# Reordering the VectorE work of the last mixing iteration: rank slots, output tiles, softmax normalisation and transpose

A Trainium2 kernel in raw Bass, reviewed for correctness before it was run.

## The reference

~~~python
import numpy as np
import jax
import jax.numpy as jnp
def _softmax(x, axis=-1):
    return jax.nn.softmax(x, axis=axis)
def _gelu(x):
    return jax.nn.gelu(x, approximate=True)
def _silu(x):
    return jax.nn.silu(x)
def _sigmoid(x):
    return jax.nn.sigmoid(x)
def _layernorm(x, axis=-1, eps=1e-05):
    m = jnp.mean(x, axis=axis, keepdims=True)
    v = jnp.var(x, axis=axis, keepdims=True)
    return (x - m) / jnp.sqrt(v + eps)
def _scatter_add(tgt, idx, src, axis=0):
    return tgt.at[idx].add(src)
def _segment_sum(src, seg, n):
    return jax.ops.segment_sum(src, seg, n)
kernel_name = 'mk_decoder_preln_d1_seqx_r4_682b52'
def setup_inputs(seed: int=0):
    np.random.seed(seed)
    _w = jnp.asarray
    def _rec_inputs():
        import jax
        import jax.numpy as jnp
        _rk = jax.random.key(seed)
        x = -0.0002928 + 1 * jax.random.normal(jax.random.fold_in(_rk, 1), (8, 512, 256), jnp.float32)
        _lenS = 512 - jax.random.randint(jax.random.fold_in(_rk, 7), (8,), 0, max(1, 512 // 4) + 1, jnp.int32)
        _lenS2 = 64 - jax.random.randint(jax.random.fold_in(_rk, 8), (8,), 0, max(1, 64 // 4) + 1, jnp.int32)
        _ctx_1024P = jax.random.normal(jax.random.fold_in(_rk, 11), (8, 16, 256), jnp.float32)
        _ctx_1024c = jax.random.dirichlet(jax.random.fold_in(_rk, 511), 0.3 * jnp.ones((16,), jnp.float32), (8, 64))
        _ctx_1024t = jnp.einsum('bsk,bkd->bsd', _ctx_1024c, _ctx_1024P)
        _ctx_1024t = _ctx_1024t * jax.lax.rsqrt(jnp.mean(jnp.square(_ctx_1024t)) + 1e-12) * 0.953939
        ctx_1024 = -1.39393e-06 + 0.999914 * (_ctx_1024t + 0.3 * jax.random.normal(jax.random.fold_in(_rk, 611), (8, 64, 256), jnp.float32))
        _validS = jnp.arange(512)[None, :] < _lenS[:, None]
        _validS2 = jnp.arange(64)[None, :] < _lenS2[:, None]
        _causal = jnp.tril(jnp.ones((512, 512), dtype=bool))
        mask_BxSxS2_if1 = jnp.where(jnp.ones((8, 512, 64), dtype=bool), 1, 0).astype(jnp.int32)
        return (x, ctx_1024, mask_BxSxS2_if1)
    x, ctx_1024, mask_BxSxS2_if1 = _rec_inputs()
    def _L0_attn_setup():
        import jax, jax.numpy as jnp
        import numpy as np
        D_MODEL = 256
        N_HEADS = 16
        HEAD_DIM = D_MODEL // N_HEADS
        WINDOW = 128
        PREFIX = 16
        B = 2
        S = 1024
        def _windowed_global_attention(q, k, v):
            Bb, H, S_, Dh = q.shape
            W, P = (WINDOW, PREFIX)
            C = S_ // W
            scale = 1.0 / np.sqrt(Dh).astype(np.float32)
            qc = q.reshape(Bb, H, C, W, Dh)
            kp = jnp.pad(k, ((0, 0), (0, 0), (W, 0), (0, 0)))
            vp = jnp.pad(v, ((0, 0), (0, 0), (W, 0), (0, 0)))
            tail_idx = jnp.arange(C)[:, None] * W + jnp.arange(2 * W)[None, :]
            kt = kp[:, :, tail_idx, :]
            vt = vp[:, :, tail_idx, :]
            kg = k[:, :, :P, :]
            vg = v[:, :, :P, :]
            sg = jnp.einsum('bhcqd,bhkd->bhcqk', qc, kg) * scale
            st = jnp.einsum('bhcqd,bhckd->bhcqk', qc, kt) * scale
            q_pos = jnp.arange(C)[:, None] * W + jnp.arange(W)[None, :]
            kt_pos = jnp.arange(C)[:, None] * W - W + jnp.arange(2 * W)[None, :]
            mg = jnp.arange(P)[None, None, :] <= q_pos[:, :, None]
            diff = q_pos[:, :, None] - kt_pos[:, None, :]
            mt = (diff >= 0) & (diff < W) & (kt_pos[:, None, :] >= P)
            neg = jnp.asarray(-1000000000.0, sg.dtype)
            scores = jnp.concatenate([jnp.where(mg[None, None], sg, neg), jnp.where(mt[None, None], st, neg)], axis=-1)
            attn = jax.nn.softmax(scores, axis=-1)
            vcat = jnp.concatenate([jnp.broadcast_to(vg[:, :, None], (Bb, H, C, P, Dh)), vt], axis=3)
            out = jnp.einsum('bhcqk,bhckd->bhcqd', attn, vcat)
            return out.reshape(Bb, H, S_, Dh)
        key = jax.random.key(seed)
        k1, k2, k3 = jax.random.split(key, 3)
        x = jax.random.normal(k1, (B, S, D_MODEL), dtype=jnp.float32)
        w_qkv = jax.random.normal(k2, (3 * D_MODEL, D_MODEL), dtype=jnp.float32) * 0.02
        w_out = jax.random.normal(k3, (D_MODEL, D_MODEL), dtype=jnp.float32) * 0.02
        return {'x': x, 'w_qkv': w_qkv, 'w_out': w_out}
    _L0_attn_all = _L0_attn_setup()
    _L0_attn_in = {k: v for k, v in _L0_attn_all.items() if k in ('w_qkv', 'w_out')}
    del _L0_attn_all
    def _L0_xattn_setup():
        import jax, jax.numpy as jnp
        import numpy as np
        HIDDEN = 256
        HEADS = 16
        D_K = HIDDEN // HEADS
        B, S = (2, 512)
        def _split_heads(x):
            b, s, _ = x.shape
            return x.reshape(b, s, HEADS, D_K).transpose(0, 2, 1, 3)
        key = jax.random.key(seed)
        ks = jax.random.split(key, 12)
        sc = 1.0 / np.sqrt(HIDDEN)
        return {'q': jax.random.normal(ks[0], (B, S, HIDDEN), jnp.float32), 'k': jax.random.normal(ks[1], (B, S, HIDDEN), jnp.float32), 'v': jax.random.normal(ks[2], (B, S, HIDDEN), jnp.float32), 'mask': jnp.ones((B, S, S), jnp.int32), 'Wq': jax.random.normal(ks[3], (HIDDEN, HIDDEN), jnp.float32) * sc, 'bq': jnp.zeros((HIDDEN,), jnp.float32), 'Wk': jax.random.normal(ks[4], (HIDDEN, HIDDEN), jnp.float32) * sc, 'bk': jnp.zeros((HIDDEN,), jnp.float32), 'Wv': jax.random.normal(ks[5], (HIDDEN, HIDDEN), jnp.float32) * sc, 'bv': jnp.zeros((HIDDEN,), jnp.float32), 'Wo': jax.random.normal(ks[6], (HIDDEN, HIDDEN), jnp.float32) * sc, 'bo': jnp.zeros((HIDDEN,), jnp.float32)}
    _L0_xattn_all = _L0_xattn_setup()
    _L0_xattn_in = {k: v for k, v in _L0_xattn_all.items() if k in ('Wq', 'bq', 'Wk', 'bk', 'Wv', 'bv', 'Wo', 'bo')}
    del _L0_xattn_all
    def _L0_ffn_setup():
        import jax, jax.numpy as jnp
        import numpy as np
        D = 256
        H = 4
        DF = 1024
        E = 8
        EPS = 1e-05
        def _layer_norm(x, g, b):
            mu = jnp.mean(x, axis=-1, keepdims=True)
            var = jnp.mean(jnp.square(x - mu), axis=-1, keepdims=True)
            return (x - mu) * jax.lax.rsqrt(var + EPS) * g + b
        def _mha(x, Wqkv, bqkv, Wo, bo):
            S, B, _ = x.shape
            hd = D // H
            qkv = x @ Wqkv.T + bqkv
            q, k, v = jnp.split(qkv, 3, axis=-1)
            to_heads = lambda t: t.reshape(S, B, H, hd).transpose(1, 2, 0, 3)
            q, k, v = (to_heads(q), to_heads(k), to_heads(v))
            scores = jnp.einsum('bhqd,bhkd->bhqk', q, k) * (1.0 / np.sqrt(hd))
            att = jax.nn.softmax(scores, axis=-1)
            o = jnp.einsum('bhqk,bhkd->bhqd', att, v)
            o = o.transpose(2, 0, 1, 3).reshape(S, B, D)
            return o @ Wo.T + bo
        def _moe(x, Wg, W1, b1, W2, b2):
            S, B, _ = x.shape
            xf = x.reshape(S * B, D)
            logits = xf @ Wg.T
            idx = jnp.argmax(logits, axis=-1)
            out = jnp.zeros_like(xf)
            for e in range(E):
                m = (idx == e)[:, None].astype(xf.dtype)
                h = jax.nn.relu(xf @ W1[e] + b1[e])
                out = out + m * (h @ W2[e] + b2[e])
            return out.reshape(S, B, D)
        key = jax.random.key(seed)
        ks = jax.random.split(key, 16)
        S, B = (128, 8)
        s = lambda k, shape, fan: jax.random.normal(k, shape, jnp.float32) * (1.0 / np.sqrt(fan))
        return {'x': jax.random.normal(ks[0], (S, B, D), jnp.float32), 'Wqkv': s(ks[1], (3 * D, D), D), 'bqkv': jnp.zeros((3 * D,), jnp.float32), 'Wo': s(ks[2], (D, D), D), 'bo': jnp.zeros((D,), jnp.float32), 'g1': jnp.ones((D,), jnp.float32), 'be1': jnp.zeros((D,), jnp.float32), 'g2': jnp.ones((D,), jnp.float32), 'be2': jnp.zeros((D,), jnp.float32), 'Wg': s(ks[3], (E, D), D), 'W1': s(ks[4], (E, D, DF), D), 'b1': jnp.zeros((E, DF), jnp.float32), 'W2': s(ks[5], (E, DF, D), DF), 'b2': jnp.zeros((E, D), jnp.float32)}
    _L0_ffn_all = _L0_ffn_setup()
    _L0_ffn_in = {k: v for k, v in _L0_ffn_all.items() if k in ('Wqkv', 'bqkv', 'Wo', 'bo', 'g1', 'be1', 'g2', 'be2', 'Wg', 'W1', 'b1', 'W2', 'b2')}
    del _L0_ffn_all
    return {'x': x, 'ctx_1024': ctx_1024, 'mask_BxSxS2_if1': mask_BxSxS2_if1, 'L0_attn_w_qkv': _L0_attn_in['w_qkv'], 'L0_attn_w_out': _L0_attn_in['w_out'], 'L0_xattn_Wq': _L0_xattn_in['Wq'], 'L0_xattn_bq': _L0_xattn_in['bq'], 'L0_xattn_Wk': _L0_xattn_in['Wk'], 'L0_xattn_bk': _L0_xattn_in['bk'], 'L0_xattn_Wv': _L0_xattn_in['Wv'], 'L0_xattn_bv': _L0_xattn_in['bv'], 'L0_xattn_Wo': _L0_xattn_in['Wo'], 'L0_xattn_bo': _L0_xattn_in['bo'], 'L0_ffn_Wqkv': _L0_ffn_in['Wqkv'], 'L0_ffn_bqkv': _L0_ffn_in['bqkv'], 'L0_ffn_Wo': _L0_ffn_in['Wo'], 'L0_ffn_bo': _L0_ffn_in['bo'], 'L0_ffn_g1': _L0_ffn_in['g1'], 'L0_ffn_be1': _L0_ffn_in['be1'], 'L0_ffn_g2': _L0_ffn_in['g2'], 'L0_ffn_be2': _L0_ffn_in['be2'], 'L0_ffn_Wg': _L0_ffn_in['Wg'], 'L0_ffn_W1': _L0_ffn_in['W1'], 'L0_ffn_b1': _L0_ffn_in['b1'], 'L0_ffn_W2': _L0_ffn_in['W2'], 'L0_ffn_b2': _L0_ffn_in['b2']}
def reference(x, ctx_1024, mask_BxSxS2_if1, L0_attn_w_qkv, L0_attn_w_out, L0_xattn_Wq, L0_xattn_bq, L0_xattn_Wk, L0_xattn_bk, L0_xattn_Wv, L0_xattn_bv, L0_xattn_Wo, L0_xattn_bo, L0_ffn_Wqkv, L0_ffn_bqkv, L0_ffn_Wo, L0_ffn_bo, L0_ffn_g1, L0_ffn_be1, L0_ffn_g2, L0_ffn_be2, L0_ffn_Wg, L0_ffn_W1, L0_ffn_b1, L0_ffn_W2, L0_ffn_b2):
    import jax
    import jax.numpy as jnp
    def _L0_attn_ref(x, w_qkv, w_out):
        import jax, jax.numpy as jnp
        import numpy as np
        D_MODEL = 256
        N_HEADS = 16
        HEAD_DIM = D_MODEL // N_HEADS
        WINDOW = 128
        PREFIX = 16
        B = 2
        S = 1024
        def _windowed_global_attention(q, k, v):
            Bb, H, S_, Dh = q.shape
            W, P = (WINDOW, PREFIX)
            C = S_ // W
            scale = 1.0 / np.sqrt(Dh).astype(np.float32)
            qc = q.reshape(Bb, H, C, W, Dh)
            kp = jnp.pad(k, ((0, 0), (0, 0), (W, 0), (0, 0)))
            vp = jnp.pad(v, ((0, 0), (0, 0), (W, 0), (0, 0)))
            tail_idx = jnp.arange(C)[:, None] * W + jnp.arange(2 * W)[None, :]
            kt = kp[:, :, tail_idx, :]
            vt = vp[:, :, tail_idx, :]
            kg = k[:, :, :P, :]
            vg = v[:, :, :P, :]
            sg = jnp.einsum('bhcqd,bhkd->bhcqk', qc, kg) * scale
            st = jnp.einsum('bhcqd,bhckd->bhcqk', qc, kt) * scale
            q_pos = jnp.arange(C)[:, None] * W + jnp.arange(W)[None, :]
            kt_pos = jnp.arange(C)[:, None] * W - W + jnp.arange(2 * W)[None, :]
            mg = jnp.arange(P)[None, None, :] <= q_pos[:, :, None]
            diff = q_pos[:, :, None] - kt_pos[:, None, :]
            mt = (diff >= 0) & (diff < W) & (kt_pos[:, None, :] >= P)
            neg = jnp.asarray(-1000000000.0, sg.dtype)
            scores = jnp.concatenate([jnp.where(mg[None, None], sg, neg), jnp.where(mt[None, None], st, neg)], axis=-1)
            attn = jax.nn.softmax(scores, axis=-1)
            vcat = jnp.concatenate([jnp.broadcast_to(vg[:, :, None], (Bb, H, C, P, Dh)), vt], axis=3)
            out = jnp.einsum('bhcqk,bhckd->bhcqd', attn, vcat)
            return out.reshape(Bb, H, S_, Dh)
        Bb, S_, Dm = x.shape
        qkv = x @ w_qkv.T
        q, k, v = jnp.split(qkv, 3, axis=-1)
        def heads(t):
            return t.reshape(Bb, S_, N_HEADS, HEAD_DIM).transpose(0, 2, 1, 3)
        q, k, v = (heads(q), heads(k), heads(v))
        o = _windowed_global_attention(q, k, v)
        o = o.transpose(0, 2, 1, 3).reshape(Bb, S_, Dm)
        return o @ w_out.T
    def _L0_xattn_ref(q, k, v, mask, Wq, bq, Wk, bk, Wv, bv, Wo, bo):
        import jax, jax.numpy as jnp
        import numpy as np
        HIDDEN = 256
        HEADS = 16
        D_K = HIDDEN // HEADS
        B, S = (2, 512)
        def _split_heads(x):
            b, s, _ = x.shape
            return x.reshape(b, s, HEADS, D_K).transpose(0, 2, 1, 3)
        qh = _split_heads(q @ Wq.T + bq)
        kh = _split_heads(k @ Wk.T + bk)
        vh = _split_heads(v @ Wv.T + bv)
        scores = jnp.einsum('bhqd,bhkd->bhqk', qh, kh) / np.sqrt(D_K).astype(np.float32)
        scores = jnp.where(mask[:, None, :, :] == 0, jnp.float32(-1000000000.0), scores)
        probs = jax.nn.softmax(scores, axis=-1)
        ctx = jnp.einsum('bhqk,bhkd->bhqd', probs, vh)
        concat = ctx.transpose(0, 2, 1, 3).reshape(q.shape[0], -1, HIDDEN)
        return concat @ Wo.T + bo
    def _L0_ffn_ref(x, Wqkv, bqkv, Wo, bo, g1, be1, g2, be2, Wg, W1, b1, W2, b2):
        import jax, jax.numpy as jnp
        import numpy as np
        D = 256
        H = 4
        DF = 1024
        E = 8
        EPS = 1e-05
        def _layer_norm(x, g, b):
            mu = jnp.mean(x, axis=-1, keepdims=True)
            var = jnp.mean(jnp.square(x - mu), axis=-1, keepdims=True)
            return (x - mu) * jax.lax.rsqrt(var + EPS) * g + b
        def _mha(x, Wqkv, bqkv, Wo, bo):
            S, B, _ = x.shape
            hd = D // H
            qkv = x @ Wqkv.T + bqkv
            q, k, v = jnp.split(qkv, 3, axis=-1)
            to_heads = lambda t: t.reshape(S, B, H, hd).transpose(1, 2, 0, 3)
            q, k, v = (to_heads(q), to_heads(k), to_heads(v))
            scores = jnp.einsum('bhqd,bhkd->bhqk', q, k) * (1.0 / np.sqrt(hd))
            att = jax.nn.softmax(scores, axis=-1)
            o = jnp.einsum('bhqk,bhkd->bhqd', att, v)
            o = o.transpose(2, 0, 1, 3).reshape(S, B, D)
            return o @ Wo.T + bo
        def _moe(x, Wg, W1, b1, W2, b2):
            S, B, _ = x.shape
            xf = x.reshape(S * B, D)
            logits = xf @ Wg.T
            idx = jnp.argmax(logits, axis=-1)
            out = jnp.zeros_like(xf)
            for e in range(E):
                m = (idx == e)[:, None].astype(xf.dtype)
                h = jax.nn.relu(xf @ W1[e] + b1[e])
                out = out + m * (h @ W2[e] + b2[e])
            return out.reshape(S, B, D)
        y = _layer_norm(x + _mha(x, Wqkv, bqkv, Wo, bo), g1, be1)
        z = _layer_norm(y + _moe(y, Wg, W1, b1, W2, b2), g2, be2)
        return z
    x = x + _L0_attn_ref(_layernorm(x, axis=-1), L0_attn_w_qkv, L0_attn_w_out)
    x = x + _L0_xattn_ref(_layernorm(x, axis=-1), ctx_1024, ctx_1024, mask_BxSxS2_if1, L0_xattn_Wq, L0_xattn_bq, L0_xattn_Wk, L0_xattn_bk, L0_xattn_Wv, L0_xattn_bv, L0_xattn_Wo, L0_xattn_bo)
    x = x + _L0_ffn_ref(_layernorm(x, axis=-1), L0_ffn_Wqkv, L0_ffn_bqkv, L0_ffn_Wo, L0_ffn_bo, L0_ffn_g1, L0_ffn_be1, L0_ffn_g2, L0_ffn_be2, L0_ffn_Wg, L0_ffn_W1, L0_ffn_b1, L0_ffn_W2, L0_ffn_b2)
    return x
_drawn_inputs = setup_inputs
def setup_inputs(seed=0):
    import zlib
    import numpy as np
    out = dict(_drawn_inputs(seed))
    spreads = {'L0_xattn_bq': (0.0, 0.1),
     'L0_xattn_bk': (0.0, 0.8),
     'L0_xattn_bv': (0.0, 0.1),
     'L0_xattn_bo': (0.0, 0.1),
     'L0_ffn_bqkv': (0.0, 0.1),
     'L0_ffn_bo': (0.0, 0.1),
     'L0_ffn_g1': (1.0, 0.2),
     'L0_ffn_be1': (0.0, 0.1),
     'L0_ffn_g2': (1.0, 0.2),
     'L0_ffn_be2': (0.0, 0.1),
     'L0_ffn_b1': (0.0, 0.277),
     'L0_ffn_b2': (0.0, 0.1)}
    factors = {}
    for name, (base, spread) in spreads.items():
        noise = np.random.default_rng([zlib.crc32(name.encode()), seed]).standard_normal(out[name].shape)
        drawn = base * np.exp(spread * noise) if base else spread * noise
        out[name] = jnp.asarray(drawn.astype(out[name].dtype))
    for name, factor in factors.items():
        out[name] = (out[name] * factor).astype(out[name].dtype)
    return out
~~~

## The kernel before

This version passed the check below.

Parts that the change does not touch are left out, as marked.

~~~python
from contextlib import ExitStack
from dataclasses import dataclass
from itertools import islice
import concourse.bass as bass
from concourse import mybir
F32 = mybir.dt.float32
BF16 = mybir.dt.bfloat16
I32 = mybir.dt.int32
U32 = mybir.dt.uint32
ALU = mybir.AluOpType
ACT = mybir.ActivationFunctionType
AX = mybir.AxisListType
P = 128
B, S, D = 8, 512, 256
KD = D // P
TILES = S // P
HEADS, HD = 16, 16
WINDOW, PREFIX = 128, 16
CTX = 64
PAIRS = HEADS // 2
PARTS = 6
SPLIT_ROWS = PARTS * HD
SHIFT_ROWS = SPLIT_ROWS + 2
PAIRED = ((0, 0), (0, 1), (0, 2), (1, 0), (1, 1), (2, 0))
EPS = 1e-5
QK_SCALE = HD ** -0.5
GROUP = 4
GROUPS = HEADS // GROUP
HEAD_COLS = 3 * 256 + 128
GROUP_COLS = GROUP * HEAD_COLS + 256
NEG = -(2.0 ** 30)
NEG_MASK = -(2.0 ** 100)
LEAST = -(2.0 ** 127)
class Signal:
    def __init__(self, ctx, nc, name, per, ahead=0):
        self.sem = ctx.enter_context(nc.semaphore(name))
# ... lines 37 to 66 left out
CROSS_FILLS = ["s3", "oT0", "oT1", "out0", "out1", "xT2_0", "xT2_1", "q2_0", "q2_1", "shiftT2", "out2_0", "out2_1"]
FRONT_FILLS = ["xT0", "xT1", "q0", "k0", "q1", "k1", "shiftA", "v0", "v1"]
FILLS = ["s3", "oT0", "oT1", "xT0", "xT1", "out0", "out1", "q0", "k0", "xT2_0", "xT2_1", "q2_0", "q2_1", "s0",
         "q1", "shiftB", "k1", "s1", "shiftT2", "s2", "shiftA", "ctxT", "k2", "v2", "out2_0", "out2_1", "v0", "v1"]
FIRST_FILLS = [f for f in FILLS if f not in CROSS_FILLS]
LAST_FILLS = ["s3", "oT0", "oT1", "out0", "out1", "xT2_0", "xT2_1", "q2_0", "q2_1", "s0", "shiftB", "s1", "shiftT2",
              "ctxT", "k2", "s2"]
HELD_FILLS = {"held_v2": "v2", "held_out2_0": "out2_0", "held_out2_1": "out2_1"}
END_FILLS = ["s3", "oT0", "oT1", "out0", "out1", "held_v2", "xT2_0", "xT2_1", "q2_0", "q2_1", "shiftT2",
                 "held_out2_0", "held_out2_1", "out2_0", "out2_1"]
PROJECTIONS = ("q0", "k0", "q1", "k1")
HALF = HEADS // 2
MASKED_BY_PE = (0, 1)
ALONE = (-1, 0)
PREFIX_FILL = (TILES, 0)
HALF_ORDER = [(0, 0), (0, 1), (1, 0), (1, 1), (1, 2), (1, 3), (2, 0), (2, 1), (2, 2), (2, 3), PREFIX_FILL, (3, 0), (3, 1), (3, 2), (3, 3)]
CROSS_MAX, HALF_MAX = 2 * TILES, len(HALF_ORDER)
BEFORE_CROSS = 0
BEFORE_CONTEXT = GROUPS - 1
SCORE_MAX = CROSS_MAX + 2 * HALF_MAX
MAX_AHEAD = 3 * HALF_MAX - SCORE_MAX
CROSS_EXP, WINDOW_EXP = PAIRS, 9 * GROUPS
CROSS_SUMS, WINDOW_SUMS = KD, GROUPS
def attention_program(nc, t, mem, later_loads, x_in, group_loaded, x2_stored, waits_passed):
    ctx = ExitStack()
    with ctx:
        def sb(name, shape, dt=F32):
            return ctx.enter_context(nc.sbuf_tensor(name, shape, dt))
# ... lines 95 to 306 left out
        with nc.Block() as block:
# ... lines 308 to 451 left out
            def _(pool):
# ... lines 453 to 483 left out
                def output_bias(n):
                    pool.wait_ge(ln2_done.sem, ln2_done.count(n, TILES))
                    nc.gpsimd.tensor_tensor(x1_of(n)[:, :, :], x1_of(n)[:, :, :],
                                            b_o2[:, :].unsqueeze(1).broadcast_to([P, TILES, D]),
                                            ALU.add).then_inc(x1b_ready.sem, 1)
                def closing(n):
                    layernorm_rstd(nc, pool, moments2, veps2, eps[:, :], half[:, :], rstd2, ln2_moments, ln2_veps, ln2_rstd, n)
                    pool.wait_ge(ln2_done.sem, ln2_done.count(n, TILES))
# ... lines 492 to 541 left out
                iteration(B - 1, last=True, ahead=False)
                closing(B)
            @block.vector
            def _(dve):
# ... lines 546 to 647 left out
                def second_norm(n):
                    dve.wait_ge(ln2_rstd.sem, ln2_rstd.count(n, 1))
                    for c in range(TILES):
                        nc.vector.scalar_tensor_tensor(xn2[:, c, :], x1_of(n)[:, c, :], moments2[:, c, 0:1],
                                                       rstd2[:, c:c + 1].broadcast_to([P, D]),
                                                       ALU.subtract, ALU.mult).then_inc(ln2_done.sem, 1)
                def closing(n):
                    own = x1_of(n)
                    normalise_heads(n, GROUPS - 1)
# ... lines 657 to 780 left out
                iteration(B - 1, last=True, ahead=False)
                closing(B)
            @block.scalar
            def _(act):
# ... lines 785 to 847 left out
                def context_query_middle(n, tile):
                    act.wait_ge(q2_left.sem, q2_left.count(n, tile + 1))
                    nc.scalar.activation(q2_parts[:, 1, tile, :], q2_rest[:, tile, :], ACT.Copy).then_inc(q2_mid.sem, 1)
                def closing(n, m):
                    probs_claim(n, user_window(n, 3))
                    head_exps(n, 3, 0)
# ... lines 854 to 1002 left out
                iteration(B - 1, last=True)
                closing(B - 1, B)
                act.wait_ge(ln_done.sem, ln_done.count(B, 0))
                act.wait_ge(x2_ready.sem, x2_ready.count(B, 1))
# ... lines 1007 to 1010 left out
            def _(pe):
# ... lines 1012 to 1222 left out
                def context_values(n, tile, side):
# ... lines 1224 to 1239 left out
                    if side == 1:
                        mm.then_inc(probs_used.sem, 1)
                def closing(n, m):
                    def window_step(g, j):
                        window_values(n, g, j, prefix_first)
# ... lines 1245 to 1505 left out
                iteration(B - 1, last=True)
                closing(B - 1, B)
                keep_warm(ps_max[:, 0, :], 8)
N_CONST = 6 + 5 + 4
REGION = B * S + P
SPARE_TILES = 10
ROW = D + 4
NO_TOKEN = float(1 << 20)
E, DF = 8, 1024
KF = DF // P
MH, MD = 4, 64
M_SCALE = MD ** -0.5
POS = 16
NGROUPS = S // (TILES * POS)
STEPS = B * S // P + E - 1
TABLE = STEPS + 2
CONSTS_SET = 5
TABLE_STEPS = 14
WEIGHT_LOADS = 16 * (2 + E * (KD + 1))
ROUTE_FILLS = ["out0", "out1", "out2", "out3", "ranks"]
HALVES_FILLS = ["out0", "out1", "ranks_held", "out2", "out3", "ranks0", "ranks1"]
GATED = D + E
PROJECT_FILLS = ["xT0", "xT1", "q0", "q1", "k0", "k1", "v0", "v1", "v2", "v3"]
MIX_FILLS = ["xT0", "xT1", "out0", "out1", "out2", "out3", "q0", "q1", "k0", "k1", "v0", "v1", "v2", "v3", "ranks"]
OPENING_FILLS = [f for f in MIX_FILLS if f not in ROUTE_FILLS]
CLOSING_FILLS = ["out0", "out1", "out2", "out3"]
QUADS, QUAD = 4, 32
BLOCKS = TILES * MH
def mixing_constants(ctx, nc, t):
# ... lines 1535 to 1548 left out
    for name, (shape, dt, src) in shapes.items():
        tensor = consts[name] = ctx.enter_context(nc.sbuf_tensor("m_" + name, shape, dt))
# ... lines 1551 to 1577 left out
def first_steps(ctx, nc):
    return FirstSteps(ctx.enter_context(nc.sbuf_tensor("e_row", [P, UNROLL, ROW], F32)),
                      ctx.enter_context(nc.sbuf_tensor("e_w1_now", [P, 2, KD, DF], F32)),
                      [Signal(ctx, nc, f"e_row_loaded{u}", 16) for u in range(UNROLL)],
                      Signal(ctx, nc, "e_w1_ready", KD))
def mixing_program(nc, t, mem, consts, keep, ahead, x_in, group_loaded, x2_stored, waits_passed):
    ctx = ExitStack()
    with ctx:
        def sb(name, shape, dt=F32):
            return ctx.enter_context(nc.sbuf_tensor(name, shape, dt))
# ... lines 1588 to 1701 left out
        def released(n, name):
            kind, k = name.rstrip("0123"), int(name[-1]) if name[-1] in "0123" else 0
            sig, count = {
                "xT": (xT_ready, KD + k + 1), "q": (q_ready, KD + k + 1), "k": (k_ready, KD + k + 1),
                "v": (v_ready, TILES + k + 1), "out": (mixed_ready, k + 1), "ranks": (next_row_ready, k + 1),
                "ranks_held": (next_row_ready, 0),
            }[kind]
# ... lines 1709 to 1712 left out
        def work_filled(n, name):
            if name == "ranks" and n == NGROUPS - 1:
                n, name = NGROUPS, "ranks_held"
            return sum(len(work_order(m)) for m in range(-1, n)) + work_order(n).index(name) + 1
        def work_bank(n, name):
            return ps_work[:, (work_filled(n, name) + 1) % 2, :]
        def work_claim(pe, n, name):
            if name == "ranks" and n == NGROUPS - 1:
                n, name = NGROUPS, "ranks_held"
            order = work_order(n)
# ... lines 1723 to 1736 left out
        with nc.Block() as block:
# ... lines 1738 to 1825 left out
                            out=t["sorted"], out_offset=bass.IndirectOffsetOnAxis(ap=slot[:, (n - 1) % 2, c:c + 1], axis=0),
                            in_=rows[:, (n - 1) % 2, c, :], in_offset=None).then_inc(rows_sent[(n - 1) % 2].sem, 16)
                def iteration(n, ahead=True, more=True):
                    if ahead:
                        for h in range(2):
                            if n > 0:
                                pool.wait_ge(mixed_ready.sem, mixed_ready.count(n, 2 * h + 2))
                            bias(n + 1, h)
                    if n > 0:
                        for k, own in enumerate(post_norm_parts(n)):
                            post_norm_rstd(n, k, own)
                            logits(n, k, own)
                    if more:
                        ln_first(n + 2)
                    if n > 0:
                        number_rows(n)
                ln_first(0)
                position_mask()
                pool.wait_ge(consts_set.sem, CONSTS_SET)
                for h in range(2):
                    bias(0, h)
                ln_first(1)
                iteration(0)
                iteration(1)
                for n in range(2, NGROUPS):
                    iteration(n, ahead=n < NGROUPS - 1, more=n < NGROUPS - 2)
                    send_rows(n - 1)
                send_rows(NGROUPS - 1, (0, 1))
                iteration(NGROUPS, ahead=False, more=False)
                send_rows(NGROUPS - 1, (2, 3))
                for part in range(2):
                    send_rows(NGROUPS, (2 * part, 2 * part + 1), part)
                for sent in rows_sent:
                    pool.wait_ge(sent.sem, sent.count(NGROUPS // 2, 0))
            @block.vector
            def _(dve):
                def ln_statistics(m):
                    if isinstance(m, int) and m == 0:
                        dve.wait_ge(group_loaded.sem, 16 * (B - 1 + TILES))
                    else:
                        dve.wait_ge(x_loaded.sem, x_loaded.count(m, 16 * B))
                    layernorm_statistics(nc, dve, x_in, stats, moments, passed, ln_stats, ln_moments, m)
                def ln_apply(m):
                    if m > 0:
                        dve.wait_ge(xnb_ready.sem, xnb_ready.count(m, 0))
                        dve.wait_ge(xT_ready.sem, xT_ready.count(m, 0))
                    layernorm_apply(nc, dve, x_in, xn, moments, rstd, ln_rstd, ln_done, m)
                wide_blocks = [P, 2, BLOCKS // 2, QUAD]
                def shift_scores(n):
                    dve.wait_ge(scores_full.sem, scores_full.count(n, 1))
                    ps = ps_scores[:, :, 0:BLOCKS // 2 * QUAD].rearrange("p o (b k) -> p o b k", k=QUAD)
                    nc.vector.tensor_reduce(least[:, :, :], ps, AX.X, ALU.max, negate=True).then_inc(least_ready.sem, 1)
                    dve.wait_ge(least_ready.sem, least_ready.count(n, 1))
                    nc.vector.tensor_tensor(probs[:, :, :, :], ps, least[:, :, :].unsqueeze(3).broadcast_to(wide_blocks),
                                            ALU.add).then_inc(shifted_ready.sem, 1)
                def sum_up(n):
                    dve.wait_ge(exp_done.sem, exp_done.count(n, 1))
                    nc.vector.tensor_reduce(total[:, :, :], probs[:, :, :, :], AX.X, ALU.add).then_inc(total_ready.sem, 1)
                def normalise(n):
                    dve.wait_ge(total_ready.sem, total_ready.count(n, 1))
                    nc.vector.reciprocal(scale[:, :, :], total[:, :, :]).then_inc(scale_ready.sem, 1)
                    dve.wait_ge(scale_ready.sem, scale_ready.count(n, 1))
                    nc.vector.tensor_tensor(probs[:, :, :, :], probs[:, :, :, :],
                                            scale[:, :, :].unsqueeze(3).broadcast_to(wide_blocks), ALU.mult
                                            ).then_inc(probs_ready.sem, 1)
                def turn(n):
                    dve.wait_ge(probs_ready.sem, probs_ready.count(n, 1))
                    if n > 0:
                        dve.wait_ge(heads_full.sem, heads_full.count(n, 0))
                    nc.vector.transpose(probsT[:, :, :, :].rearrange("p a b k -> p (a b k)"),
                                        probs[:, :, :, :].rearrange("p a b k -> p (a b k)")).then_inc(turned.sem, 1)
                def mix(n, i):
                    if i == 0:
                        dve.wait_ge(xnb_ready.sem, xnb_ready.count(n, 0))
                    if i == 0:
                        dve.wait_ge(gate_kept.sem, gate_kept.count(n, 0))
                    ps = work_take(dve, n, f"out{i}")
                    nc.vector.tensor_tensor(mixed[:, i, :], ps[:, 0:GATED], xnb[:, (n - 1) % 2, i, :], ALU.add
                                            ).then_inc(mixed_ready.sem, 1)
                def make_gates():
                    for k in range(KD):
                        scaled_by_norm = w_qkv[:, k, 3 * D:3 * D + E]
                        nc.vector.tensor_scalar(scaled_by_norm, w_g[:, k, :], g1_column[:, k:k + 1], None, ALU.mult).then_inc(gates_made.sem, 1)
                        nc.vector.tensor_scalar(gates[:, k, 0, :], w_g[:, k, :], g1_column[:, k:k + 1], None, ALU.mult).then_inc(gates_made.sem, 1)
                        nc.vector.tensor_scalar(gates[:, k, 1, :], w_g[:, k, :], be1_column[:, k:k + 1], None, ALU.mult).then_inc(gates_made.sem, 1)
                        nc.vector.tensor_scalar(gates[:, k, 2, :], w_g[:, k, :], g1_column[:, k:k + 1], b_o_column[:, k:k + 1],
                                                ALU.mult, ALU.mult).then_inc(gates_made.sem, 1)
                def keep_gate(n):
                    dve.wait_ge(v_ready.sem, v_ready.count(n, TILES))
                    if n == 0:
                        dve.wait_ge(gates_ready.sem, 3)
                    nc.vector.tensor_tensor(xnb[:, n % 2, :, D:GATED], v[:, :, D:GATED],
                                            gate_sums[:, 2:3, :].broadcast_to([P, TILES, E]), ALU.add).then_inc(gate_kept.sem, 1)
                def post_norm_statistics(n, own):
                    dve.wait_ge(mixed_ready.sem, mixed_ready.count(n, own.stop))
                    for c in range(own.start, own.stop):
                        nc.vector.bn_stats(stats1[:, c, :], mixed[:, c, 0:D]).then_inc(ln1_stats.sem, 1)
                    wait_apart(dve, passed, ln1_stats.sem, ln1_stats.count(n, own.stop))
                    for c in range(own.start, own.stop):
                        nc.vector.bn_aggr(moments1[:, c, :], stats1[:, c, :]).then_inc(ln1_moments.sem, 1)
                def post_norm_scale(n, own):
                    dve.wait_ge(ln1_moments.sem, ln1_moments.count(n, own.stop))
                    for c in range(own.start, own.stop):
                        nc.vector.scalar_tensor_tensor(mixed[:, c, 0:D], mixed[:, c, 0:D], moments1[:, c, 0:1], g1[:, :],
                                                       ALU.subtract, ALU.mult).then_inc(ln1_scaled.sem, 1)
                def post_norm_apply(n, k, own):
                    dve.wait_ge(ln1_rstd.sem, ln1_rstd.count(n, k + 1))
                    dve.wait_ge(ln1_scaled.sem, ln1_scaled.count(n, own.stop))
                    if n >= 3:
                        sent = rows_sent[(n - 1) % 2]
                        dve.wait_ge(sent.sem, sent.count((n - 1) // 2, 0))
                    for c in range(own.start, own.stop):
                        nc.vector.scalar_tensor_tensor(rows[:, (n - 1) % 2, c, 0:D], mixed[:, c, 0:D], rstd1[:, c:c + 1], be1[:, :],
                                                       ALU.mult, ALU.add).then_inc(y_ready.sem, 1)
                def choose(n, own, part):
                    wide = [P, own.stop - own.start, E]
                    dve.wait_ge(logit_steps.sem, logit_steps.count(n, 4 * part + 4))
                    own_logit = logit[:, 3, own, :]
                    nc.vector.tensor_reduce(best[:, own], own_logit, AX.X, ALU.max).then_inc(choice_steps.sem, 1)
                    dve.wait_ge(choice_steps.sem, choice_steps.count(n, 4 * part + 1))
                    nc.vector.tensor_tensor(is_best[:, own, :], own_logit, best[:, own].unsqueeze(2).broadcast_to(wide),
                                            ALU.is_equal).then_inc(choice_steps.sem, 1)
                    dve.wait_ge(choice_steps.sem, choice_steps.count(n, 4 * part + 2))
                    nc.vector.tensor_tensor(order[:, own, :], is_best[:, own, :], descending[:, :].unsqueeze(1).broadcast_to(wide),
                                            ALU.mult).then_inc(choice_steps.sem, 1)
                    dve.wait_ge(choice_steps.sem, choice_steps.count(n, 4 * part + 3))
                    nc.vector.tensor_reduce(first[:, own], order[:, own, :], AX.X, ALU.max).then_inc(choice_steps.sem, 1)
                    dve.wait_ge(choice_steps.sem, choice_steps.count(n, 4 * part + 4))
                    nc.vector.tensor_tensor(chosen[:, own, :], order[:, own, :], first[:, own].unsqueeze(2).broadcast_to(wide),
                                            ALU.is_equal).then_inc(chosen_ready.sem, 1)
                def slots(n, own, part, name):
                    wide = [P, own.stop - own.start, E]
                    bank = work_take(dve, n, name)
                    ps, totals = bank[:, 0:TILES * E].rearrange("p (c e) -> p c e", c=TILES), bank[:, TILES * E:(TILES + 1) * E]
                    dve.wait_ge(next_row_kept.sem, next_row_kept.count(n, part))
                    nc.vector.tensor_tensor(place[:, own, :], ps[:, own, :], next_row[:, 0, :].unsqueeze(1).broadcast_to(wide),
                                            ALU.add).then_inc(place_ready.sem, 1)
                    nc.vector.tensor_tensor(next_row[:, 1, :], totals, next_row[:, 0, :], ALU.add).then_inc(next_row_ready.sem, 1)
                    dve.wait_ge(place_ready.sem, place_ready.count(n, part + 1))
                    nc.vector.tensor_tensor(own_place[:, own, :], place[:, own, :], chosen[:, own, :],
                                            ALU.mult).then_inc(own_place_ready.sem, 1)
                    dve.wait_ge(own_place_ready.sem, own_place_ready.count(n, part + 1))
                    nc.vector.tensor_reduce(slot_f[:, own], own_place[:, own, :], AX.X, ALU.add).then_inc(slot_f_ready.sem, 1)
                    dve.wait_ge(slot_f_ready.sem, slot_f_ready.count(n, part + 1))
                    nc.vector.tensor_copy(slot[:, (n - 1) % 2, own], slot_f[:, own]).then_inc(slot_ready.sem, 1)
                    dve.wait_ge(next_row_ready.sem, next_row_ready.count(n, part + 1))
                    nc.vector.tensor_copy(next_row[:, 0, :], next_row[:, 1, :]).then_inc(next_row_kept.sem, 1)
                def iteration(n, more=True):
                    route = n > 0
                    shift_scores(n)
                    if n > 1:
                        slots(n - 1, whole, 0, "ranks")
                    if route:
                        mix(n, 0)
                    sum_up(n)
                    if route:
                        mix(n, 1)
                        mix(n, 2)
                    normalise(n)
                    if route:
                        mix(n, 3)
                    turn(n)
                    keep_gate(n)
                    if route:
                        post_norm_statistics(n, whole)
                    if more:
                        ln_statistics(n + 2)
                    if route:
                        post_norm_scale(n, whole)
                        post_norm_apply(n, 0, whole)
                        choose(n, whole, 0)
                    if more:
                        ln_apply(n + 2)
                def last_route(n):
                    first_half, second_half = post_norm_parts(n)
                    for k, own in enumerate((first_half, second_half)):
                        for c in range(own.start, own.stop):
                            mix(n, c)
                        if k == 0:
                            slots(n - 1, whole, 0, "ranks")
                        post_norm_statistics(n, own)
                        post_norm_scale(n, own)
                        post_norm_apply(n, k, own)
                    for k, own in enumerate((first_half, second_half)):
                        choose(n, own, k)
                        slots(n, own, k, f"ranks{k}")
                def step_tables():
                    done = 0
                    def then(instruction):
                        nonlocal done
                        done += 1
                        instruction.then_inc(tables.sem, 1)
                        dve.wait_ge(tables.sem, done)
                    dve.wait_ge(next_row_kept.sem, next_row_kept.count(NGROUPS, 2))
                    dve.wait_ge(weights_loaded.sem, WEIGHT_LOADS)
                    then(nc.vector.tensor_tensor(counts[:, :], next_row[:, 0, :], region0[:, :], ALU.subtract))
                    wide = [P, E, 64]
                    then(nc.vector.tensor_tensor(tile_need[:, :, :], counts[:, :].unsqueeze(2).broadcast_to(wide),
                                                 tile_rows[:, :].unsqueeze(1).broadcast_to(wide), ALU.is_gt))
                    then(nc.vector.tensor_reduce(tiles_of[:, :], tile_need[:, :, :], AX.X, ALU.add))
                    wide = [P, E, E]
                    then(nc.vector.tensor_tensor(tiles_upto_all[:, :, :], tiles_of[:, :].unsqueeze(1).broadcast_to(wide),
                                                 upto[:, :].rearrange("p (a b) -> p a b", a=E), ALU.mult))
                    then(nc.vector.tensor_reduce(tiles_upto[:, :], tiles_upto_all[:, :, :], AX.X, ALU.add))
                    wide = [P, TABLE, E]
                    then(nc.vector.tensor_tensor(gone[:, :, :], steps[:, :].unsqueeze(2).broadcast_to(wide),
                                                 tiles_upto[:, :].unsqueeze(1).broadcast_to(wide), ALU.is_ge))
                    then(nc.vector.tensor_reduce(expert_f[:, :], gone[:, :, :], AX.X, ALU.add))
                    then(nc.vector.tensor_tensor(passed_tiles[:, :, :], gone[:, :, :],
                                                 tiles_of[:, :].unsqueeze(1).broadcast_to(wide), ALU.mult))
                    then(nc.vector.tensor_reduce(step0[:, :], passed_tiles[:, :, :], AX.X, ALU.add))
                    then(nc.vector.tensor_tensor(row_a[:, :], steps[:, :], step0[:, :], ALU.subtract))
                    then(nc.vector.tensor_scalar(row_b[:, :], row_a[:, :], float(P), None, ALU.mult))
                    then(nc.vector.scalar_tensor_tensor(row_f[:, :], expert_f[:, :], float(REGION), row_b[:, :],
                                                        ALU.mult, ALU.add))
                    then(nc.vector.tensor_copy(keep["row_table"][:, :], row_f[:, :]))
                    then(nc.vector.tensor_scalar(keep["expert_table"][:, :], expert_f[:, :], float(E - 1), None, ALU.min))
                    assert done == TABLE_STEPS
                nc.vector.tensor_copy(next_row[:, 0, :], region0[:, :]).then_inc(next_row_kept.sem, 1)
                whole = slice(0, TILES)
                make_gates()
                ln_statistics(0)
                ln_apply(0)
                ln_statistics(1)
                ln_apply(1)
                for n in range(NGROUPS):
                    iteration(n, more=n < NGROUPS - 2)
                last_route(NGROUPS)
                step_tables()
            @block.scalar
            def _(act):
                def exps(n):
                    act.wait_ge(shifted_ready.sem, shifted_ready.count(n, 1))
                    nc.scalar.activation(probs[:, :, :, :], probs[:, :, :, :], ACT.Exp).then_inc(exp_done.sem, 1)
                def take_heads(n):
                    act.wait_ge(heads_full.sem, heads_full.count(n, 1))
                    for tile in range(KD):
                        ps = ps_heads[:, :, TILES * QUAD * tile:TILES * QUAD * (tile + 1)]
                        nc.scalar.activation(oT[:, tile, :].rearrange("p (c r q) -> p r c q", r=QUADS, q=QUAD),
                                             ps.rearrange("p r (c q) -> p r c q", q=QUAD), ACT.Identity,
                                             bias=b_v[:, tile:tile + 1]).then_inc(oT_ready.sem, 1)
                def features(n):
                    for k in range(KD):
                        ps = work_take(act, n, f"xT{k}")
                        nc.scalar.activation(xT[:, k, :], ps, ACT.Copy).then_inc(xT_ready.sem, 1)
                def queries(n):
                    for tile in range(KD):
                        ps = work_take(act, n, f"q{tile}")
                        nc.scalar.activation(qT[:, tile, :], ps, ACT.Identity, scale=M_SCALE,
                                             bias=b_qs[:, tile:tile + 1]).then_inc(q_ready.sem, 1)
                def keys(n):
                    for tile in range(KD):
                        ps = work_take(act, n, f"k{tile}")
                        nc.scalar.activation(kT[:, tile, :], ps, ACT.Identity,
                                             bias=b_k[:, tile:tile + 1]).then_inc(k_ready.sem, 1)
                def values(n):
                    if n >= 0:
                        act.wait_ge(gate_kept.sem, gate_kept.count(n, 1))
                    for c in range(TILES):
                        ps = work_take(act, n, f"v{c}")
                        nc.scalar.activation(v[:, c, :], ps[:, 0:GATED], ACT.Copy).then_inc(v_ready.sem, 1)
                def take_w_o_back():
                    act.wait_ge(gates_summed.sem, 1)
                    nc.scalar.activation(w_o_back[:, :, :], ps_heads[:, 0, :].rearrange("p (j n) -> p j n", j=KD),
                                         ACT.Copy).then_inc(gates_ready.sem, 1)
                    act.wait_ge(gates_summed.sem, 2)
                    nc.scalar.activation(gate_sums[:, :, :], ps_heads[:, 2, 0:3 * E].rearrange("p (i e) -> p i e", i=3),
                                         ACT.Copy).then_inc(gates_ready.sem, 1)
                def take_gated_w_o():
                    act.wait_ge(gates_summed.sem, 3)
                    nc.scalar.activation(w_o[:, :, D:GATED], ps_heads[:, 1, 0:KD * E].rearrange("p (k e) -> p k e", k=KD),
                                         ACT.Copy).then_inc(gates_ready.sem, 1)
                def iteration(n, project=True):
                    if project:
                        features(n)
                    exps(n)
                    if project:
                        queries(n)
                        keys(n)
                    take_heads(n)
                    if project:
                        values(n)
                take_w_o_back()
                act.wait_ge(consts_set.sem, CONSTS_SET)
                features(-1)
                act.wait_ge(mask_made.sem, 3)
                for r in range(QUADS):
                    own = slice(QUAD * r, QUAD * (r + 1))
                    nc.scalar.activation(mask_pos[own, :], own_position[own, :, :].rearrange("p i s -> p (i s)")[:, own],
                                         ACT.Copy).then_inc(mask_made.sem, 1)
                queries(-1)
                keys(-1)
                take_gated_w_o()
                values(-1)
                for n in range(NGROUPS):
                    iteration(n, project=n < NGROUPS - 1)
                act.wait_ge(tables.sem, TABLE_STEPS)
                act.wait_ge(weights_loaded.sem, WEIGHT_LOADS)
                ahead.take_weights(nc, act, keep, 0, 0)
            @block.tensor
            def _(pe):
                def features(n):
                    for k in range(KD):
                        ps = work_claim(pe, n, f"xT{k}")
                        for c in range(TILES):
                            if k == 0:
                                pe.wait_ge(ln_done.sem, ln_done.next(n, c + 1))
                            mm = nc.tensor.transpose(ps[:, c * P:(c + 1) * P], xn[:, c, k * P:(k + 1) * P], identf[:, :])
                        mm.then_inc(work_full.sem, 1)
                def query_or_key(n, j):
                    pe.wait_ge(xT_ready.sem, xT_ready.next(n, KD))
                    ps = work_claim(pe, n, ("q0", "q1", "k0", "k1")[j])
# ... lines 2138 to 2207 left out
                def output(n, tiles=range(TILES)):
                    for c in tiles:
# ... lines 2210 to 2215 left out
                        mm.then_inc(work_full.sem, 1)
                def ranks(n, own=slice(0, TILES), part=0, name="ranks"):
                    ps = work_claim(pe, n, name)
                    pe.wait_ge(chosen_ready.sem, chosen_ready.count(n, part + 1))
# ... lines 2220 to 2230 left out
                def iteration(n, project=True, route=True):
# ... lines 2232 to 2242 left out
                    if route and project:
                        ranks(n)
                pe.sem_inc(next_row_ready.sem, 1)
                pe.sem_inc(place_ready.sem, 1)
# ... lines 2247 to 2261 left out
                output(NGROUPS, (0, 1))
                ranks(NGROUPS - 1)
                output(NGROUPS, (2, 3))
                pe.wait_ge(shifted_ready.sem, shifted_ready.count(NGROUPS, 0))
                keep_warm(32)
                ranks(NGROUPS, slice(0, 2), 0, "ranks0")
                keep_warm(5)
                ranks(NGROUPS, slice(2, TILES), 1, "ranks1")
                keep_warm(36)
UNROLL = 4
ROUNDS = -(-STEPS // UNROLL)
LAST_STEPS = STEPS - UNROLL * (ROUNDS - 1)
def expert_program(nc, t, mem, identf, keep, ahead, waits_passed):
    ctx = ExitStack()
    with ctx:
        def sb(name, shape, dt=F32):
            return ctx.enter_context(nc.sbuf_tensor(name, shape, dt))
# ... lines 2279 to 2493 left out
def decoder_block(nc, t):
    t["x2"] = nc.dram_tensor("x2_rows", [B, S, D], F32, kind="Internal").ap()
    t["x2_groups"] = t["x2"].rearrange("s (g p) d -> g s p d", g=NGROUPS)
    t["ctx_k_parts"] = nc.dram_tensor("ctx_k_parts", [3, HD, HEADS, CTX], BF16, kind="Internal").ap()
    t["sorted"] = nc.dram_tensor("sorted_rows", [E * REGION + SPARE_TILES * P, ROW], F32, kind="Internal").ap()
    with ExitStack() as ctx:
        ps_ab = ctx.enter_context(nc.psum_tensor("ps_ab", [P, 4, 512], F32))
        mem = {name: ctx.enter_context(nc.psum_tensor(name, [P, 2, 512], F32)) for name in ("ps_c", "ps_d")}
        mem.update(ps_ab=ps_ab, ps_a=ps_ab[:, 0:2, :], ps_b=ps_ab[:, 2:4, :])
        consts, loads = mixing_constants(ctx, nc, t)
        x_in = ctx.enter_context(nc.sbuf_tensor("x_in", [P, TILES, D], F32))
# ... lines 2505 to 2509 left out
        keep = {name: ctx.enter_context(nc.sbuf_tensor("keep_" + name, shape, F32)) for name, shape in shapes.items()}
        for name in ("row_table", "expert_table"):
            keep[name] = ctx.enter_context(nc.sbuf_tensor("keep_" + name, [P, TABLE], I32))
# ... lines 2513 to 2549 left out
def kernel(**inputs):
# ... lines 2551 to 2572 left out
    for name, a in laid.items():
        a = np.ascontiguousarray(a)
        arrays["in_" + name] = a
        t[name] = nc.dram_tensor("in_" + name, a.shape, mybir.dt.from_np(a.dtype), kind="ExternalInput").ap()
    out = nc.dram_tensor("out", [B * S, D], F32, kind="ExternalOutput").ap()
# ... lines 2578 to 2582 left out
~~~

## The change

In the last pass of the mixing loop no further group has to be projected, so the softmax chain on VectorE is the critical path. The change lets that pass sum, normalise and transpose its probabilities before it turns the previous group's ranks into row slots. The last two output tiles follow the slots, and all other passes keep their order. The aim is to hand `probsT` to TensorE earlier at the tail of the loop.

~~~diff
--- before.py
+++ after.py
@@ -1972,20 +1972,27 @@
                     nc.vector.tensor_copy(next_row[:, 0, :], next_row[:, 1, :]).then_inc(next_row_kept.sem, 1)
                 def iteration(n, more=True):
                     route = n > 0
                     shift_scores(n)
-                    if n > 1:
+                    closing = n == NGROUPS - 1
+                    if n > 1 and not closing:
                         slots(n - 1, whole, 0, "ranks")
                     if route:
                         mix(n, 0)
                     sum_up(n)
                     if route:
                         mix(n, 1)
+                        if not closing:
+                            mix(n, 2)
+                    normalise(n)
+                    if closing:
+                        turn(n)
+                        slots(n - 1, whole, 0, "ranks")
                         mix(n, 2)
-                    normalise(n)
                     if route:
                         mix(n, 3)
-                    turn(n)
+                    if not closing:
+                        turn(n)
                     keep_gate(n)
                     if route:
                         post_norm_statistics(n, whole)
                     if more:
~~~

## The check

The check is the build for the chip, then a run in the instruction-level simulator with its race detector on. The run must end, and the outputs must be finite and agree with the reference within bounds. The ways it can end:

A. it passes
B. a data race: two accesses to the same memory (SBUF, PSUM or DRAM) that nothing orders, a PSUM bank conflict among them
C. a semaphore race: a wait that different increments can meet, or an increment or clear that is not ordered with a wait and can change what the wait sees
D. deadlock or hang: instructions wait on each other for ever, whether the build finds the cycle, the simulator stops, or the run times out
E. NaN or inf turns up in an output or on the way
F. wrong values: finite, but they differ from the reference by more than the check allows
G. a read of memory that was never written or still holds another tile's data, or an access out of bounds
H. the build refuses the kernel: no space, an operand or instruction that the hardware rules do not allow, or a check of the builder such as low-precision accumulation
I. the chip stops the program with an error

## The review, before the run

`NGROUPS` is 512 // (4 * 16) = 8, so `closing` holds only for n = 7. Passes 0 to 6 emit the same VectorE stream as before.

**VectorE order at n = 7.** Before: `shift_scores(7)`, `slots(6)`, `mix(7,0)`, `sum_up`, `mix(7,1)`, `mix(7,2)`, `normalise`, `mix(7,3)`, `turn`. After: `shift_scores(7)`, `mix(7,0)`, `sum_up`, `mix(7,1)`, `normalise`, `turn`, `slots(6)`, `mix(7,2)`, `mix(7,3)`.

**Work banks (least trusted).** `ps_work` has two banks, chosen by `(work_filled(n, name) + 1) % 2`. TensorE fills them in `work_order`, and `work_claim` must wait until the fill two places earlier has been released.
- TensorE issues `ranks(6)` at the end of its iteration 6 (`if route and project: ranks(n)`). It is also the last entry of `MIX_FILLS`. Only `ranks` of n = 7 is remapped to `ranks_held`.
- Iteration 7 projects nothing, so its fills are `CLOSING_FILLS`: out0, out1, out2, out3.
- Assuming the evident list per pass, the counts are 10 for n = -1, 10 for n = 0 and 15 for each of n = 1..6. `ranks(6)` is then fill 110 in bank 1, out0 is fill 111 in bank 0, and out1 is fill 112 in bank 1.
- Whatever the earlier totals, out1 is two fills after `ranks(6)` and shares its bank.

**Who releases that bank.** `released` maps `"ranks"` to `(next_row_ready, k + 1)` with k = 0, so out1's claim needs `next_row_ready.count(6, 1)`. With one increment per pass that is 7. TensorE gives one by `pe.sem_inc(next_row_ready.sem, 1)` and `slots(1)` to `slots(5)` give five, which makes 6. The seventh comes only from `slots(6)`.

**The wait cycle.**
- VectorE reaches `mix(7,1)`, whose `work_take(dve, n, "out1")` waits on `work_full` for out1.
- TensorE is in order and stands before out1, waiting for `next_row_ready` from `slots(6)`.
- `slots(6)` is behind `mix(7,1)` in VectorE's own stream.

Neither can move. `mix(7,0)` passes, because out0's claim needs only v3 of iteration 6, released by ScalarE. Holding back `mix(n, 2)` is one tile too late: out1, not out2, is the first tile that needs the ranks' bank. In passes 2 to 6 the early `slots(n - 1)` serves the same need for `xT1`.

The bodies of `work_order` and `work_claim` are partly omitted. A claim without this wait would let TensorE overwrite the ranks before `slots(6)` read them. That would be a race on PSUM, which the Trainium skill's page "PSUM — Partial Sum Buffer" says must be semaphore-guarded by bank. The `"ranks"` entry in `released` shows that the wait exists.

**Other engines.** ScalarE's `exps(7)` needs only `shifted_ready`, so `sum_up(7)` completes. `take_heads(7)` then waits for heads that need `turn(7)`, which is never reached. GpSimd stalls on slots and mixed tiles that never come. No other engine increments `next_row_ready` at this point.

**Checked and safe.**
- `turn(7)` waits for `probs_ready` and for `heads_full.count(7, 0)`, which is the previous pass. Moving it earlier is sound.
- `normalise` still follows `sum_up` and waits on `total_ready`.
- `slots(6)` keeps its internal waits on `place_ready`, `own_place_ready`, `slot_f_ready`, `next_row_ready` and `next_row_kept`. Its `slot` half, index 1, was last used by group 4, and `post_norm_apply(6)` in the previous pass waits for sent rows on `rows_sent[1]`.
- `mix` still runs 0, 1, 2, 3, so the `mixed_ready` counts keep their meaning. `keep_gate(7)` and `post_norm_statistics(7)` still come after all four.
- Increment totals per pass are unchanged. Only their positions moved.
- Shapes, dtypes, operands and arithmetic are untouched, so the build has nothing new to refuse, and values would match if the program ran on.

The skill's page "Debugging Trainium Hangs" lists an unsatisfiable set of semaphore waits first among causes of a kernel-level hang, and this is one.

Chances: A 4%, B 2%, C 1%, D 91%, E 0.3%, F 0.7%, G 0.5%, H 0.3%, I 0.2%.

Forecast: D

## The result

The version deadlocked.

~~~text
DeadlockException: Deadlock detected!
simulate(): machine quiescent with 38 timeline(s) still parked — deadlock:
  core 0 I-5306: parked on SemWait { wait: SyncWait { sync_type: semaphore, id: 232, ant_name: Some("m_tables"), wait_mode: sem_ge_imm, wait_value: Some(14), wait_reg: None }, receive_overhead_ns: 0 }
  core 0 I-5632: parked on SemWait { wait: SyncWait { sync_type: semaphore, id: 194, ant_name: Some("m_ln1_moments"), wait_mode: sem_ge_imm, wait_value: Some(28), wait_reg: None }, receive_overhead_ns: 35 }
  core 0 I-5634: parked on DeviceAcquire { device: Engine { engine: Pool, component: WAIT_STAGE }, role: OTHER, parts: DeviceParts { mask: 65535, mode: 0 } }
  core 0 I-5636: parked on DeviceAcquire { device: Engine { engine: Pool, component: WAIT_STAGE }, role: OTHER, parts: DeviceParts { mask: 65535, mode: 0 } }
  core 0 I-5638: parked on DeviceAcquire { device: Engine { engine: Pool, component: WAIT_STAGE }, role: OTHER, parts: DeviceParts { mask: 65535, mode: 0 } }
  core 0 I-5640: parked on DeviceAcquire { device: Engine { engine: Pool, component: WAIT_STAGE }, role: OTHER, parts: DeviceParts { mask: 65535, mode: 0 } }
  core 0 I-6329: parked on SemWait { wait: SyncWait { sync_type: semaphore, id: 199, ant_name: Some("m_work_full"), wait_mode: sem_ge_imm, wait_value: Some(112), wait_reg: None }, receive_overhead_ns: 7 }
  core 0 I-6331: parked on DeviceAcquire { device: Engine { engine: DVE, component: WAIT_STAGE }, role: OTHER, parts: DeviceParts { mask: 65535, mode: 0 } }
  core 0 I-6333: parked on DeviceAcquire { device: Engine { engine: DVE, component: WAIT_STAGE }, role: OTHER, parts: DeviceParts { mask: 65535, mode: 0 } }
  core 0 I-6335: parked on DeviceAcquire { device: Engine { engine: DVE, component: WAIT_STAGE }, role: OTHER, parts: DeviceParts { mask: 65535, mode: 0 } }
  core 0 I-6733: parked on SemWait { wait: SyncWait { sync_type: semaphore, id: 212, ant_name: Some("m_heads_full"), wait_mode: sem_ge_imm, wait_value: Some(8), wait_reg: None }, receive_overhead_ns: 8 }
  core 0 I-6734: parked on DeviceAcquire { device: Engine { engine: Activation, component: WAIT_STAGE }, role: OTHER, parts: DeviceParts { mask: 65535, mode: 0 } }
  core 0 I-6736: parked on DeviceAcquire { device: Engine { engine: Activation, component: WAIT_STAGE }, role: OTHER, parts: DeviceParts { mask: 65535, mode: 0 } }
  core 0 I-8288: parked on DeviceAcquire { device: Engine { engine: PE, component: WAIT_STAGE }, role: OTHER, parts: DeviceParts { mask: 65535, mode: 0 } }
[cut]
~~~

## The repair

A later version passed the same check. Against the failing version:

~~~diff
--- before.py
+++ after.py
@@ -1968,31 +1968,30 @@
                     nc.vector.tensor_reduce(slot_f[:, own], own_place[:, own, :], AX.X, ALU.add).then_inc(slot_f_ready.sem, 1)
                     dve.wait_ge(slot_f_ready.sem, slot_f_ready.count(n, part + 1))
                     nc.vector.tensor_copy(slot[:, (n - 1) % 2, own], slot_f[:, own]).then_inc(slot_ready.sem, 1)
                     dve.wait_ge(next_row_ready.sem, next_row_ready.count(n, part + 1))
                     nc.vector.tensor_copy(next_row[:, 0, :], next_row[:, 1, :]).then_inc(next_row_kept.sem, 1)
                 def iteration(n, more=True):
                     route = n > 0
                     shift_scores(n)
                     closing = n == NGROUPS - 1
-                    if n > 1 and not closing:
+                    if n > 1:
                         slots(n - 1, whole, 0, "ranks")
                     if route:
                         mix(n, 0)
                     sum_up(n)
                     if route:
                         mix(n, 1)
                         if not closing:
                             mix(n, 2)
                     normalise(n)
                     if closing:
                         turn(n)
-                        slots(n - 1, whole, 0, "ranks")
                         mix(n, 2)
                     if route:
                         mix(n, 3)
                     if not closing:
                         turn(n)
                     keep_gate(n)
                     if route:
                         post_norm_statistics(n, whole)
                     if more:
~~~

## Which parts matter

Each of these was run through the same check:

- only the part of the repair at lines 1977 to 1977 (from `if n > 1 and not closing:`) of the failing version: failed with a data race ("PsumBankConflict: PSUM bank conflict (core 0): DVE READ(ps_d) and the earlier PE WRITE(ps_d) both use PSUM bank 7, partitions 0-31, and nothing orders them: the earlier instruction is PE instruction #5626 and engine DVE is only synchronized with PE instructions through #5622. Two engines may not access one 2048-byte PSUM bank within the same 32-partition quadrant at the same time, reads included and whether or not their bytes overlap (here partitions 0-127 on PE and 0-127 on DVE): the bank is one single-ported RAM per partition and the hardware does not ")
- only the part of the repair at lines 1989 to 1989 (from `slots(n - 1, whole, 0, "ranks")`) of the failing version: deadlocked, as before

## Why

**The fault.** `NGROUPS` is 512 // (4 * 16) = 8, so `closing` is true only in VectorE's pass n = 7. There the change skips the early `slots(n - 1, whole, 0, "ranks")` and issues it after `mix(n, 1)`, `normalise(n)` and `turn(n)`.

`slots(6)` is the only reader of TensorE's `ranks(6)`, and its `next_row` add releases that work bank. The table in `released` says so: `"ranks": (next_row_ready, k + 1)`.

**The arithmetic.** The bodies of `work_order` and `work_claim` are partly left out, so the fills per pass are taken from the named lists.
- `OPENING_FILLS` and `PROJECT_FILLS` have 10 entries each, so 10 fills are taken for n = -1 and 10 for n = 0. `MIX_FILLS` has 15, used for n = 1 to 6. That makes 20 + 90 = 110 fills, the last being `ranks(6)`.
- The closing pass fills out0 (111), out1 (112), out2 (113) and out3 (114).
- `work_bank` alternates two banks, so `ranks(6)`, out1 and out3 share one.

**The cycle, in code order.** On TensorE, `ranks(6)` ends iteration 6, then out0 is claimed, then out1. On VectorE, `mix(7, 1)` comes first and `slots(6)` later.
- TensorE, before out1, waits for the release by `slots(6)`.
- VectorE, in `mix(7, 1)`, waits for out1, with `slots(6)` still behind it.

**The message.** I-6329 is parked on `m_work_full` at 112, which is out1 by the count above; the next parked entries wait for the DVE wait stage. `m_heads_full` at 8 fits ScalarE in `take_heads(7)`, whose heads need `turn(7)`. `m_ln1_moments` at 28 fits GpSimd in pass 7: seven groups of four tiles, and the last four come from `post_norm_statistics(7)`, after the mixes. These two follow from the cycle and do not cause it.

**The repair.** The `if n > 1:` line puts `slots(6)` ahead of the mixes again, so out1's bank is released before VectorE waits for out1. Removing the later call is needed because otherwise `slots(6)` would run twice. The runs of parts decide this:
- Only the condition: a `PsumBankConflict` on `ps_d`, bank 7, between a DVE read and a PE write. The best fit is the second `slots(6)`, whose `work_take` asks only for an already satisfied fill, reading the old ranks bank while TensorE writes out3 into it. Which write it was is inferred.
- Only the removal: deadlock as before, since `slots(6)` is then never issued in the pass.

Together they cure the fault: the consumer again precedes the wait that depends on it. The delayed `mix(n, 2)` and the early `turn(n)` remain in the passing version and have nothing to do with the deadlock.

**Not settled.** The printed part of the log gives no semaphore for TensorE; I-8288 shows only its wait stage. The full repair moves nothing but `slots(6)`, so TensorE must depend, directly or through another engine, on something that call does. That it is `next_row_ready` rests on `released`. The log does not name the engine of I-5306, parked on `m_tables` at 14; that count comes from `step_tables`, which VectorE never reaches. Whether the repaired order saves time is not shown.

## On a chip

A chip should hang too: the semaphore waits cannot be satisfied in the emitted program order, and the Trainium skill's page "Debugging Trainium Hangs" names unsatisfiable waits as a cause of kernel-level hangs. This rests on that page and the code; no chip run is shown.

## The review in hindsight

The review was right in both letter and cause. The deciding step was to count the fills across the pass boundary: "Whatever the earlier totals, out1 is two fills after `ranks(6)` and shares its bank." It then set this against VectorE's order, where "`slots(6)` is behind `mix(7,1)`". Its number for out1, 112, is the value the simulator printed for `m_work_full`. It also saw that holding back only `mix(n, 2)` is one tile too late.

It inferred the claim's wait from the `released` table although the body of `work_claim` was partly left out, and it said so. The repair agrees with the inference, since moving only `slots(6)` removed the hang.

One statement is loose: "GpSimd stalls on slots and mixed tiles that never come." The log shows it on `m_ln1_moments`, the mixed-tile path. `iteration` on GpSimd runs `post_norm_rstd` for pass 7 before `send_rows(6)`, so it does not reach a wait on the slots.

## What to carry to other kernels

When a consumer of a rotating PSUM bank is moved later in an engine's stream, find the next fill that reuses that bank and keep the consumer ahead of every wait, in its own engine's stream, for that fill or for anything the filling engine issues after it. With two banks that is the second fill after it, so number the fills across the pass boundary. When moving a call back to its old place, remove the moved copy too: here the version with both copies was reported as a bank conflict. Here the moves of `turn` and `mix(n, 2)` stayed in the version that passed; elsewhere each moved call's own waits and releases have to be checked.
